# A change to a kernel

A Trainium2 kernel in raw Bass. Each change is traced through the code before it is run; then its result is given, and at the end why.

## The inputs

The reference program's inputs, by name, type and shape:

~~~text
L0_attn_x: float32 [4, 1024, 256]
L0_attn_Wq: float32 [256, 256]
L0_attn_Wk: float32 [256, 64]
L0_attn_Wv: float32 [256, 64]
L0_attn_Wo: float32 [256, 256]
L0_ffn_router_weight: float32 [16, 256]
L0_ffn_router_bias: float32 [16]
L0_ffn_w_gate: float32 [16, 128, 256]
L0_ffn_w_up: float32 [16, 128, 256]
L0_ffn_w_down: float32 [16, 256, 128]
~~~

## The kernel

This version passes the check below. Parts that the changes do not touch are left out, as marked.

~~~python
from contextlib import ExitStack
import concourse.bass as bass
from concourse import mybir
F32 = mybir.dt.float32
F32R = mybir.dt.float32r
BF16 = mybir.dt.bfloat16
ALU = mybir.AluOpType
ACT = mybir.ActivationFunctionType
AX_X = mybir.AxisListType.X
P = 128
BANK = 512
LN_EPS = 1e-5
ROUTED_SCALE = 2.5
NEG_INF = -1.0e9
Q_PARTS = (0, 0, 1, 1, 0, 2)
K_PARTS = (0, 1, 0, 1, 2, 0)
def build_layer(nc, x, wq, wk, wv, wo, wr, bias, wg, wu, wd, out):
    NB, SEQ, D = x.shape
    T = NB * SEQ
    NT = T // P
    KC = D // P
    KV = wk.shape[1]
    HD = 16
    NH = D // HD
    NG = KV // HD
    REP = NH // NG
    E, _, I = wg.shape
    EG, PG = 4, E // 4
    NBLK = T // BANK
    TB = BANK // P
    SCALE = float(HD) ** -0.5
    NPART = len(Q_PARTS)
    KROWS = NPART * HD
    NGRP = NB * NG
    KT = SEQ // P
# ... lines 36 to 61 stand in the diff
        ident = sb("ident", [P, P], F32)
        ident_bf = sb("ident_bf", [P, P], BF16)
        bias_sb = sb("bias_sb", [P, E], F32)
# ... lines 65 to 70 stand in the diff
        wa_lo = sb("wa_lo", [P, KC, WA], F32R, sa)
        wo_sb = sb("wo_sb", [P, KC, D], F32, sa)
        xn = sb("xn", [P, TB, D], F32, sa)
        stats = sb("stats", [P, NT, 6], F32, sa)
        mv = sb("mv", [P, NT, 2], F32, sa)
        var_eps = sb("var_eps", [P, NT], F32, sa)
        std = sb("std", [P, NT], F32, sa)
# ... lines 78 to 84 stand in the diff
        num_sb = sb("num_sb", [P, 2, KC, BANK], F32, sc)
        den_sb = sb("den_sb", [P, 2, KC, BANK], F32, sc)
# ... lines 87 to 117 stand in the diff
        h = [sb(f"h{p}", [P, BANK], F32, se) for p in range(2)]
        h_hi = [sb(f"h_hi{p}", [P, BANK], F32R, se) for p in range(2)]
        h_lo = [sb(f"h_lo{p}", [P, BANK], F32R, se) for p in range(2)]
# ... lines 121 to 124 left out
        consts = sem("consts")
        wa_hi_done, wa_lo_done = sem("wa_hi_done"), sem("wa_lo_done")
        ln_step = sem("ln_step")
        ve_done, std_done, xn_done = sem("ve_done"), sem("std_done"), sem("xn_done")
# ... lines 129 to 137 stand in the diff
        st_done, exp_done, pv_done = sem("st_done"), sem("exp_done"), sem("pv_done")
        o_done, o_stored = sem("o_done"), sem("o_stored")
        scores_done, route = sem("scores_done"), sem("route")
        attn_loaded = [sem("attn_loaded0"), sem("attn_loaded1")]
        rden_done, attn_done, ahi_done, alo_done = sem("rden_done"), sem("attn_done"), sem("ahi_done"), sem("alo_done")
        y_done, acc_done = sem("y_done"), sem("acc_done")
        we_loaded = [sem("we_loaded0"), sem("we_loaded1")]
        whi_done, wlo_done = sem("whi_done"), sem("wlo_done")
        g_done, u_done, silu_done = sem("g_done"), sem("u_done"), sem("silu_done")
        h_done, hhi_done, hlo_done = sem("h_done"), sem("hhi_done"), sem("hlo_done")
# ... lines 148 to 161 stand in the diff
                last = pe.matmul(psum, l, r, start=(i == 0), stop=(i == len(terms) - 1))
            return last
        block = ctx.enter_context(nc.Block())
        @block.sync
        def _(sp):
            for c in range(NBLK):
                sp.dma_start(X[:, TB * c:TB * (c + 1), :], x_t[:, TB * c:TB * (c + 1), :]).then_inc(x_loaded[c], 16)
# ... lines 169 to 231 stand in the diff
                             wg[bass.ds(e, 1), :, :].rearrange("e (k p) i -> p (e k) i", p=P)).then_inc(we_loaded[p], 16)
                sp.dma_start(w[:, KC * I:2 * KC * I].rearrange("p (k i) -> p k i", k=KC),
                             wu[bass.ds(e, 1), :, :].rearrange("e (k p) i -> p (e k) i", p=P)).then_inc(we_loaded[p], 16)
                sp.dma_start(w[:, 2 * KC * I:WE],
                             wd[bass.ds(e, 1), :, :].rearrange("e i d -> i (e d)")).then_inc(we_loaded[p], 16)
            load_attn(0)
# ... lines 238 to 261 stand in the diff
                               pattern=[[1, EG], [-1, EG]], channel_multiplier=0).then_inc(consts, 1)
            for n in range(NBLK):
# ... lines 264 to 285 stand in the diff
                if n >= 1:
                    pool.wait_ge(ahi_done, n)
# ... lines 288 to 290 left out
        def _(act):
# ... lines 292 to 304 left out
            for c in range(NBLK):
                if c + 1 < NBLK:
                    root(c + 1)
# ... lines 308 to 326 stand in the diff
            act.activation(scores[:, :, :], logits[:, :, :], ACT.Sigmoid).then_inc(scores_done, 1)
            def exps(n):
                for s in range(STEPS):
                    for r in range(REP):
                        u = REP * s + r
                        if r == 0:
                            act.wait_ge(pv_done, STEPS * n + s - 1 + PV0)
                        act.wait_ge(st_done, UNITS * n + u + 1)
# ... lines 335 to 344 stand in the diff
                act.activation(w_hi[p][:, :], w_raw[p][:, :], ACT.Copy).then_inc(whi_done, 1)
            def silu(k, par, first=False):
                act.wait_ge(g_done, k + 1)
                if not first:
                    act.wait_ge(h_done, k - 1)
                act.activation(act_g[par][:, :], banks[par][:, :], ACT.Silu).then_inc(silu_done, 1)
# ... lines 351 to 380 stand in the diff
                step[0] += 1
                dve.wait_ge(s, step[0])
            def ln_stats(c):
# ... lines 384 to 386 left out
                for t in tiles:
                    last = dve.bn_stats(stats[:, t, :], X[:, t, :])
# ... lines 389 to 393 left out
            def ln_apply(c):
# ... lines 395 to 402 left out
                for i in range(TB):
                    t = TB * c + i
                    if c >= 1:
                        dve.wait_ge(tp_done, 2 * (c - 1) + i // 2 + 1)
# ... lines 407 to 413 stand in the diff
            dve.wait_ge(wa_hi_done, 2)
# ... lines 415 to 467 stand in the diff
            c_lo, c_hi = choice[:, :, :, 0:PG:2], choice[:, :, :, 1:PG:2]
            pair_max = work1[:, :, 0:2 * EG].rearrange("p t (g e) -> p t g e", g=EG)
# ... lines 470 to 472 left out
            first, second, third = small[:, 0, :, :], small[:, 1, :, :], small[:, 2, :, :]
# ... lines 474 to 517 left out
            r_(dve.tensor_reduce(cnt[:, 0, :], above, AX_X, ALU.add))
            r_(dve.tensor_scalar(cnt[:, 0, :], cnt[:, 0, :], 1e-20, None, ALU.add))
# ... lines 520 to 542 stand in the diff
            def gated(k, par, first=False):
                dve.wait_ge(u_done, k + 1)
                dve.wait_ge(silu_done, k + 1)
                if not first:
                    dve.wait_ge(hhi_done, k - 1)
                    dve.wait_ge(hlo_done, k - 1)
                dve.tensor_tensor(h[par][:, :], banks[2 + par][:, :], act_g[par][:, :], ALU.mult).then_inc(h_done, 1)
# ... lines 550 to 565 stand in the diff
                        final = last and p == 1
# ... lines 567 to 577 stand in the diff
                for q in range(2 * c, 2 * c + 2):
                    if q >= 2:
                        pe.wait_ge(lo_done, q - 1)
                    for t in range(2):
                        pe.wait_ge(xn_done, 2 * q + t + 1)
                        for k in range(KC):
                            at = 2 * P * k + P * t
# ... lines 585 to 588 left out
            def project(c):
                sl = slice(BANK * c, BANK * (c + 1))
                pe.wait_ge(lo_done, 2 * c + 2)
                if c == 0:
                    pe.wait_ge(wa_lo_done, 2)
                for j in range(3):
                    if c >= 1:
                        pe.wait_ge(rest_done, 3 * (c - 1) + j + 1)
                    M = P if j < 2 else KV
                    lhs = [(wa_hi[:, k, P * j:P * j + M], wa_lo[:, k, P * j:P * j + M]) for k in range(KC)]
                    three(pe, banks[2 + j][0:M, :], lhs, [xT(k, sl) for k in range(KC)]).then_inc(qk_done, 1)
                if c >= 2:
                    pe.wait_ge(vr_read, 2 * (c - 1))
                for t in range(TB):
                    at = BANK * c + P * t
# ... lines 604 to 680 stand in the diff
                sl = slice(BANK * blk, BANK * (blk + 1))
                rhs = [xT(c, sl) for c in range(KC)]
                for m, (read, done) in enumerate(((silu_done, g_done), (h_done, u_done))):
                    if not first:
                        pe.wait_ge(read, k - 1)
                    at = KC * I * m
                    lhs = [(w_hi[p][:, at + I * c:at + I * (c + 1)], w_lo[p][:, at + I * c:at + I * (c + 1)]) for c in range(KC)]
# ... lines 688 to 705 stand in the diff
                        final = last and p == 1
                        if not (final and j == NBLK - 1):
                            if j == NBLK - 1:
# ... lines 709 to 719 stand in the diff
    import concourse.bacc as bacc
    from concourse.bass_utils import run_bass_kernel_spmd
# ... lines 722 to 734 left out
~~~

## The check

Each version is built for the chip and then run in the instruction-level simulator with its race detector on. The run must end, and the outputs must be finite and agree with the reference within bounds. A version can fail by a data race, a semaphore race, a deadlock, NaN or inf, wrong values, a read of memory that it has not written, or a refusal by the build. The simulator fills memory that was never written with NaN and refuses most reads of bytes that still belong to an earlier tile.

## Change 1, to the kernel above

~~~diff
--- before.py
+++ after.py
@@ -36,26 +36,29 @@
     QB = SEQ // BANK
     STEPS = QB * KT
     UNITS = STEPS * REP
-    MX_FIRST, MX_PER = 3, 6
+    PAIRS = REP * KT
+    MX_STEPS = 13
+    RING = 3
     WA = D + 2 * KV + E
     VR = KV + E
     WE = KC * I * 2 + D
     x_t = x.rearrange("b s d -> (b s) d").rearrange("(t p) d -> p t d", p=P)
     out_t = out.rearrange("b s d -> (b s) d").rearrange("(t p) d -> p t d", p=P)
-    q_parts = nc.dram_tensor("q_parts", [3, D, T], BF16, kind="Internal").ap()
-    k_parts = nc.dram_tensor("k_parts", [3, KV, T], BF16, kind="Internal").ap()
-    attn_num = nc.dram_tensor("attn_num", [D, T], F32, kind="Internal").ap()
-    attn_sum = nc.dram_tensor("attn_sum", [D, T], F32, kind="Internal").ap()
+    q_parts = nc.dram_tensor("q_parts", [3, NB * D, SEQ], BF16, kind="Internal").ap()
+    k_parts = nc.dram_tensor("k_parts", [3, NB * KV, SEQ], BF16, kind="Internal").ap()
+    attn_num = nc.dram_tensor("attn_num", [NB * D, SEQ], F32, kind="Internal").ap()
+    attn_sum = nc.dram_tensor("attn_sum", [NB * D, SEQ], F32, kind="Internal").ap()
     with ExitStack() as ctx:
         def sb(name, shape, dt, scope=ctx):
             return scope.enter_context(nc.sbuf_tensor(name, shape, dt))
         def sem(name):
             return ctx.enter_context(nc.semaphore(name))
-        banks = [ctx.enter_context(nc.psum_tensor(f"bank{i}", [P, BANK], F32)) for i in range(8)]
+        psum = ctx.enter_context(nc.psum_tensor("psum", [P, 8 * BANK], F32))
+        banks = [psum[:, BANK * i:BANK * (i + 1)] for i in range(8)]
         X = sb("X", [P, NT, D], F32)
         xT_hi = sb("xT_hi", [P, KC, T], F32R)
         xT_lo = sb("xT_lo", [P, KC, T], F32R)
-        V_all = sb("V_all", [P, NT, NG, 2 * HD], F32)
+        V_all = sb("V_all", [P, NGRP, KT, HD], F32)
         logits = sb("logits", [P, NT, E], F32)
         scores = sb("scores", [P, NT, E], F32)
         combine = sb("combine", [P, NT, E], F32)
@@ -65,6 +68,8 @@
         earlier = sb("earlier", [P, EG, EG], F32)
         wo_hi = sb("wo_hi", [P, KC, D], F32R)
         wo_lo = sb("wo_lo", [P, KC, D], F32R)
+        w_raw = [sb(f"w_raw{p}", [P, WE], F32) for p in range(2)]
+        cnt = sb("cnt", [P, 3, NT], F32)
         sa = ExitStack()
         wa = sb("wa", [P, KC, WA], F32, sa)
         wa_hi = sb("wa_hi", [P, KC, WA], F32R, sa)
@@ -78,7 +83,7 @@
         rstd0 = sb("rstd0", [P, NT], F32, sa)
         newton = sb("newton", [P, NT], F32, sa)
         rstd = sb("rstd", [P, NT], F32, sa)
-        part = [[sb(f"part{i}_{j}", [P, 2, BANK], BF16, sa) for j in range(3)] for i in range(3)]
+        part = [[sb(f"part{i}_{j}", [P, BANK], BF16, sa) for j in range(3)] for i in range(3)]
         rest = [sb(f"rest_{j}", [P, BANK], F32, sa) for j in range(3)]
         sa.close()
         sc = ExitStack()
@@ -87,31 +92,33 @@
         attn = sb("attn", [P, KC, BANK], F32, sc)
         attn_hi = sb("attn_hi", [P, KC, BANK], F32R, sc)
         attn_lo = sb("attn_lo", [P, KC, BANK], F32R, sc)
-        choice = sb("choice", [P, NT, EG, PG], F32, sc)
-        work1 = sb("work1", [P, NT, E], F32, sc)
-        work2 = sb("work2", [P, NT, E], F32, sc)
-        work3 = sb("work3", [P, NT, E], F32, sc)
-        top8 = sb("top8", [P, NT, 8], F32, sc)
-        gsc = sb("gsc", [P, NT, EG], F32, sc)
-        small = sb("small", [P, 4, NT, EG], F32, sc)
-        cnt = sb("cnt", [P, 3, NT], F32, sc)
         sc.close()
         sa2 = ExitStack()
-        hold = sb("hold", [P, 10700], F32, sa2)
+        hold = sb("hold", [P, 8200], F32, sa2)
         bb = ExitStack()
-        QS = [sb(f"QS{p}", [P, REP, SEQ], BF16, bb) for p in range(2)]
-        KS = [sb(f"KS{p}", [P, SEQ], BF16, bb) for p in range(2)]
-        V = [sb(f"V{p}", [P, KT, 2 * HD], F32, bb) for p in range(2)]
+        QS = [sb("QS0", [P, REP, SEQ], BF16, bb)]
+        KS = [sb(f"KS{p}", [P, SEQ], BF16, bb) for p in range(RING)]
+        V = [sb(f"V{p}", [P, KT, 2 * HD], F32, bb) for p in range(RING)]
         probs = [sb(f"probs{p}", [P, REP, BANK], F32, bb) for p in range(2)]
+        qmax = sb("qmax", [P, PAIRS], F32, bb)
+        mrest = sb("mrest", [P, PAIRS], F32, bb)
+        mparts = sb("mparts", [P, 3, PAIRS], BF16, bb)
+        mrows = sb("mrows", [3 * PAIRS, P], BF16, bb)
         O_sb = sb("O_sb", [P, QB, BANK], F32, bb)
-        umax = sb("umax", [P, UNITS], F32, bb)
-        qmax = sb("qmax", [P, UNITS // 2], F32, bb)
-        mrest = sb("mrest", [P, UNITS // 2], F32, bb)
-        mparts = sb("mparts", [P, 3, UNITS // 2], BF16, bb)
-        mrows = sb("mrows", [3 * UNITS // 2, P], BF16, bb)
+        b2 = ExitStack()
+        QS += [sb(f"QS{p}", [P, REP, SEQ], BF16, b2) for p in range(1, RING)]
+        b2.close()
+        rt = ExitStack()
+        choice = sb("choice", [P, NT, EG, PG], F32, rt)
+        work1 = sb("work1", [P, NT, E], F32, rt)
+        work2 = sb("work2", [P, NT, E], F32, rt)
+        work3 = sb("work3", [P, NT, E], F32, rt)
+        top8 = sb("top8", [P, NT, 8], F32, rt)
+        gsc = sb("gsc", [P, NT, EG], F32, rt)
+        small = sb("small", [P, 4, NT, EG], F32, rt)
+        rt.close()
         bb.close()
         se = ExitStack()
-        w_raw = [sb(f"w_raw{p}", [P, WE], F32, se) for p in range(2)]
         w_hi = [sb(f"w_hi{p}", [P, WE], F32R, se) for p in range(2)]
         w_lo = [sb(f"w_lo{p}", [P, WE], F32R, se) for p in range(2)]
         act_g = [sb(f"act_g{p}", [P, BANK], F32, se) for p in range(2)]
@@ -129,9 +136,10 @@
         tp_done, hi_done, lo_done = sem("tp_done"), sem("hi_done"), sem("lo_done")
         qk_done, vr_done, vr_read = sem("qk_done"), sem("vr_done"), sem("vr_read")
         p1_done, rest_done, p2_done, p3_done = sem("p1_done"), sem("rest_done"), sem("p2_done"), sem("p3_done")
-        parts_stored = [sem("parts_stored0"), sem("parts_stored1")]
-        stacks_loaded, negmax_loaded = sem("stacks_loaded"), sem("negmax_loaded")
-        v_loaded = [sem("v_loaded0"), sem("v_loaded1")]
+        parts_stored = sem("parts_stored")
+        stacks_loaded = [sem(f"stacks_loaded{p}") for p in range(RING)]
+        v_loaded = [sem(f"v_loaded{p}") for p in range(RING)]
+        negmax_loaded = sem("negmax_loaded")
         mx_done, mx_read = sem("mx_done"), sem("mx_read")
         chain = sem("chain")
         mparts_done, mT_done, mrows_done = sem("mparts_done"), sem("mT_done"), sem("mrows_done")
@@ -148,14 +156,16 @@
         stored = sem("stored")
         EXP0 = UNITS
         PV0 = 2
-        O0 = 2
+        O0 = 1
         def ring_before(u):
             if u >= 3:
                 return u - 2
             return max(v for v in range(UNITS) if v % 3 == u) + 1 - UNITS
-        def mx_units(step):
-            lo = (step - MX_FIRST) * MX_PER
-            return range(max(lo, 0), min(max(lo + MX_PER, 0), UNITS)) if step >= MX_FIRST else range(0)
+        def mx_pairs(step):
+            s0, s1 = min(step, MX_STEPS), min(step + 1, MX_STEPS)
+            return range(PAIRS * s0 // MX_STEPS, PAIRS * s1 // MX_STEPS)
+        def turn(k):
+            return k + (k + 1) // 2 if isinstance(k, int) and k < 2 * NBLK else k + NBLK
         def three(pe, psum, lhs, rhs):
             terms = [(l, r) for (lh, ll), (rh, rl) in zip(lhs, rhs) for l, r in ((lh, rh), (lh, rl), (ll, rh))]
             for i, (l, r) in enumerate(terms):
@@ -169,63 +179,53 @@
             for n in range(NBLK):
                 for j in range(3):
                     M = P if j < 2 else KV
-                    dst = q_parts[:, P * j:P * (j + 1), :] if j < 2 else k_parts
+                    dst, row = (q_parts, D * (n // 2) + P * j) if j < 2 else (k_parts, KV * (n // 2))
                     for i in range(3):
                         sp.wait_ge((p1_done, p2_done, p3_done)[i], 3 * n + j + 1)
-                        sp.dma_start(dst[i, :, BANK * n:BANK * (n + 1)],
-                                     part[i][j][0:M, n % 2, :]).then_inc(parts_stored[n % 2], 16)
-            def load_stacks(b, g, p):
-                q0, t0 = g * (REP * HD), b * SEQ
+                        sp.dma_start(dst[i, row:row + M, BANK * (n % 2):BANK * (n % 2 + 1)],
+                                     part[i][j][0:M, :]).then_inc(parts_stored, 16)
+            def load_stacks(m, p):
                 for s, (i, j) in enumerate(zip(Q_PARTS, K_PARTS)):
                     sp.dma_start(QS[p][HD * s:HD * (s + 1), :, :],
-                                 q_parts[i, bass.ds(q0, REP * HD), bass.ds(t0, SEQ)].rearrange("(h d) t -> d h t", d=HD)
-                                 ).then_inc(stacks_loaded, 16)
+                                 q_parts[i, bass.ds(m * (REP * HD), REP * HD), :].rearrange("(h d) t -> d h t", d=HD)
+                                 ).then_inc(stacks_loaded[p], 16)
                     sp.dma_start(KS[p][HD * s:HD * (s + 1), :],
-                                 k_parts[j, bass.ds(g * HD, HD), bass.ds(t0, SEQ)]).then_inc(stacks_loaded, 16)
-            def load_v(b, g, p):
-                sp.dma_start(V[p][:, :, :], V_all[:, bass.ds(b * KT, KT), bass.ds(g, 1), :].rearrange("p t g d -> p t (g d)")
+                                 k_parts[j, bass.ds(m * HD, HD), :]).then_inc(stacks_loaded[p], 16)
+            def load_v(m, p):
+                sp.dma_start(V[p][:, :, 0:HD], V_all[:, bass.ds(m, 1), :, :].rearrange("p m t d -> p (m t) d")
                              ).then_inc(v_loaded[p], 16)
-            def negmax(n, p):
-                sp.wait_ge(mrows_done, n + 1)
+            def negmax(m, p):
+                sp.wait_ge(mrows_done, m + 1)
                 sp.dma_start(QS[p][KROWS:KROWS + 3, :, :].rearrange("a h (t q) -> a (h t) q", q=P),
                              mrows[:, :]).then_inc(negmax_loaded, 16)
-            for p in range(2):
-                sp.wait_ge(parts_stored[p], 16 * 9 * NBLK // 2)
+            def next_loads(n, p):
+                sp.wait_ge(st_done, UNITS * n + UNITS)
+                sp.wait_ge(parts_stored, 16 * 9 * NBLK)
+                load_stacks(n + RING, p)
+                sp.wait_ge(pv_done, STEPS * n + STEPS + PV0)
+                sp.wait_ge(vr_read, 2 * NBLK)
+                load_v(n + RING, p)
+            sp.wait_ge(parts_stored, 16 * 9 * NBLK)
             sp.wait_ge(vr_read, 2 * NBLK)
-            sp.wait_ge(consts, 4)
-            load_stacks(0, 0, 0)
-            load_v(0, 0, 0)
-            sp.wait_ge(stacks_loaded, 16 * 2 * NPART)
-            load_stacks(0, 1, 1)
-            load_v(0, 1, 1)
+            for p in range(RING):
+                load_stacks(p, p)
+                load_v(p, p)
             negmax(0, 0)
-            def group_io(b, half, p, nb=None, nhalf=None, more_max=True):
-                n = b * NG + half * 2 + p
-                if more_max:
-                    negmax(n + 1, 1 - p)
-                if nb is not None:
-                    sp.wait_ge(st_done, UNITS * n + UNITS)
-                    for par in range(2):
-                        sp.wait_ge(parts_stored[par], 16 * 9 * NBLK // 2)
-                    load_stacks(nb, nhalf * 2 + p, p)
-                    sp.wait_ge(pv_done, STEPS * n + STEPS + PV0)
-                    sp.wait_ge(vr_read, 2 * NBLK)
-                    load_v(nb, nhalf * 2 + p, p)
-            with sp.Fori(0, NB - 1) as b:
-                for half in range(2):
-                    for p in range(2):
-                        group_io(b, half, p, b + half, 1 - half)
-            b = NB - 1
-            for p in range(2):
-                group_io(b, 0, p, b, 1)
-            group_io(b, 1, 0)
-            group_io(b, 1, 1, more_max=False)
-            sp.wait_ge(o_stored, 16 * 2 * REP * NGRP)
-            num_v = attn_num.rearrange("(k p) t -> p k t", p=P)
-            den_v = attn_sum.rearrange("(k p) t -> p k t", p=P)
+            with sp.Fori(0, NGRP // RING - 1) as i:
+                for p in range(RING):
+                    negmax(RING * i + p + 1, (p + 1) % RING)
+                    next_loads(RING * i + p, p)
+            for n in range(NGRP - 1 - RING, NGRP - 1):
+                negmax(n + 1, (n + 1) % RING)
+                if n + RING < NGRP:
+                    next_loads(n, n % RING)
+            num_v = attn_num.rearrange("(b k p) t -> b p k t", p=P, k=KC)
+            den_v = attn_sum.rearrange("(b k p) t -> b p k t", p=P, k=KC)
             def load_attn(n):
-                sp.dma_start(num_sb[:, n % 2, :, :], num_v[:, :, BANK * n:BANK * (n + 1)]).then_inc(attn_loaded[n % 2], 16)
-                sp.dma_start(den_sb[:, n % 2, :, :], den_v[:, :, BANK * n:BANK * (n + 1)]).then_inc(attn_loaded[n % 2], 16)
+                b, cols = n // 2, slice(BANK * (n % 2), BANK * (n % 2 + 1))
+                sp.wait_ge(o_stored, 16 * 2 * REP * NG * (b + 1))
+                sp.dma_start(num_sb[:, n % 2, :, :], num_v[b, :, :, cols]).then_inc(attn_loaded[n % 2], 16)
+                sp.dma_start(den_sb[:, n % 2, :, :], den_v[b, :, :, cols]).then_inc(attn_loaded[n % 2], 16)
             def load_expert(e, p):
                 w = w_raw[p]
                 sp.dma_start(w[:, 0:KC * I].rearrange("p (k i) -> p k i", k=KC),
@@ -238,24 +238,29 @@
             load_attn(1)
             load_expert(0, 0)
             load_expert(1, 1)
+            def refill(e, p):
+                sp.wait_ge(whi_done, e - 1)
+                sp.wait_ge(wlo_done, e - 1)
+                load_expert(e, p)
             for n in range(2, NBLK):
                 sp.wait_ge(attn_done, n - 1)
                 load_attn(n)
-            with sp.Fori(0, E // 2 - 1) as i:
+                if n <= 3:
+                    refill(n, n - 2)
+            with sp.Fori(2, E // 2) as i:
                 for p in range(2):
-                    sp.wait_ge(whi_done, 2 * i + p + 1)
-                    sp.wait_ge(wlo_done, 2 * i + p + 1)
-                    load_expert(2 * i + 2 + p, p)
+                    refill(2 * i + p, p)
             for n in range(NBLK):
-                sp.wait_ge(acc_done, NT + TB * ((E - 1) * NBLK + n + 1))
+                sp.wait_ge(acc_done, TB * (turn((E - 1) * NBLK + n) + 1))
                 sp.dma_start(out_t[:, TB * n:TB * (n + 1), :], X[:, TB * n:TB * (n + 1), :]).then_inc(stored, 16)
             sp.wait_ge(stored, 16 * NBLK)
         @block.gpsimd
         def _(pool):
             pool.memset(ident[:, :], 0.0).then_inc(consts, 1)
             pool.memset(earlier[:, :, :], 1.0).then_inc(consts, 1)
-            pool.memset(V_all[:, :, :, HD:2 * HD], 1.0).then_inc(consts, 1)
-            pool.wait_ge(consts, 3)
+            for p in range(RING):
+                pool.memset(V[p][:, :, HD:2 * HD], 1.0).then_inc(v_loaded[p], 16)
+            pool.wait_ge(consts, 2)
             pool.affine_select(out=ident[:, :], in_=ident[:, :], compare_op=ALU.not_equal, fill=1.0, base=0,
                                pattern=[[-1, P]], channel_multiplier=1).then_inc(consts, 1)
             pool.affine_select(out=earlier[:, :, :], in_=earlier[:, :, :], compare_op=ALU.is_gt, fill=0.0, base=0,
@@ -264,22 +269,18 @@
                 for j in range(3):
                     M = P if j < 2 else KV
                     u = 3 * n + j
-                    if n >= 2:
-                        pool.wait_ge(parts_stored[n % 2], 16 * 9 * (n // 2))
+                    if n >= 1:
+                        pool.wait_ge(parts_stored, 16 * 9 * n)
                     pool.wait_ge(p2_done, u + 1)
                     pool.wait_ge(rest_done, u + 1)
-                    pool.tensor_tensor(part[2][j][0:M, n % 2, :], rest[j][0:M, :], part[1][j][0:M, n % 2, :],
+                    pool.tensor_tensor(part[2][j][0:M, :], rest[j][0:M, :], part[1][j][0:M, :],
                                        ALU.subtract).then_inc(p3_done, 1)
-            def store(n, b, g):
+            with pool.Fori(0, NGRP) as n:
                 pool.wait_ge(o_done, 2 * n + 2 + O0)
                 for r in range(REP):
-                    rows = bass.ds(g * (REP * HD) + r * HD, HD)
                     for dst, at in ((attn_num, 2 * HD * r), (attn_sum, 2 * HD * r + HD)):
-                        pool.dma_start(dst[rows, bass.ds(b * SEQ, SEQ)],
-                                     O_sb[at:at + HD, :, :]).then_inc(o_stored, 16)
-            with pool.Fori(0, NB) as b:
-                for g in range(NG):
-                    store(b * NG + g, b, g)
+                        pool.dma_start(dst[bass.ds(n * (REP * HD) + r * HD, HD), :],
+                                       O_sb[at:at + HD, :, :]).then_inc(o_stored, 16)
             for n in range(NBLK):
                 pool.wait_ge(attn_loaded[n % 2], 32 * (n // 2 + 1))
                 pool.wait_ge(rden_done, n + 1)
@@ -308,19 +309,19 @@
                 for q in range(2 * c, 2 * c + 2):
                     act.wait_ge(tp_done, q + 1)
                     act.activation(xT_hi[:, :, 2 * P * q:2 * P * (q + 1)],
-                                   banks[q % 2][:, :].rearrange("p (k t) -> p k t", k=KC), ACT.Copy).then_inc(hi_done, 1)
+                                   banks[q % 2].rearrange("p (k t) -> p k t", k=KC), ACT.Copy).then_inc(hi_done, 1)
                 for j in range(3):
                     M = P if j < 2 else KV
                     u = 3 * c + j
-                    if c >= 2:
-                        act.wait_ge(parts_stored[c % 2], 16 * 9 * (c // 2))
+                    if c >= 1:
+                        act.wait_ge(parts_stored, 16 * 9 * c)
                     act.wait_ge(qk_done, u + 1)
-                    act.activation(part[0][j][0:M, c % 2, :], banks[2 + j][0:M, :], ACT.Copy).then_inc(p1_done, 1)
+                    act.activation(part[0][j][0:M, :], banks[2 + j][0:M, :], ACT.Copy).then_inc(p1_done, 1)
                     act.wait_ge(rest_done, u + 1)
-                    act.activation(part[1][j][0:M, c % 2, :], rest[j][0:M, :], ACT.Copy).then_inc(p2_done, 1)
+                    act.activation(part[1][j][0:M, :], rest[j][0:M, :], ACT.Copy).then_inc(p2_done, 1)
                 act.wait_ge(vr_done, c + 1)
                 vr = banks[5 + c % 2][:, 0:TB * VR].rearrange("p (t n) -> p t n", t=TB)
-                act.activation(V_all[:, TB * c:TB * (c + 1), :, 0:HD],
+                act.activation(V_all[:, NG * (c // 2):NG * (c // 2 + 1), TB * (c % 2):TB * (c % 2 + 1), :].rearrange("p g t d -> p t g d"),
                                vr[:, :, 0:KV].rearrange("p t (g d) -> p t g d", d=HD), ACT.Copy).then_inc(vr_read, 1)
                 act.activation(logits[:, TB * c:TB * (c + 1), :], vr[:, :, KV:VR], ACT.Copy).then_inc(vr_read, 1)
             act.wait_ge(vr_read, 2 * NBLK)
@@ -335,10 +336,10 @@
                         act.activation(probs[s % 2][:, r, :], banks[u % 3][:, :], ACT.Exp, scale=SCALE).then_inc(exp_done, 1)
             with act.Fori(0, NGRP) as n:
                 exps(n)
-            for n in range(NBLK):
+            def hi_of_attn(n):
                 act.wait_ge(attn_done, n + 1)
                 if n >= 1:
-                    act.wait_ge(y_done, 2 * n)
+                    act.wait_ge(y_done, 2 * turn(2 * n - 2) + 4)
                 act.activation(attn_hi[:, :, :], attn[:, :, :], ACT.Copy).then_inc(ahi_done, 1)
             def w_split(p, loads):
                 act.wait_ge(we_loaded[p], loads)
@@ -351,30 +352,34 @@
             def hi_of_h(k, par, first=False):
                 act.wait_ge(h_done, k + 1)
                 if not first:
-                    act.wait_ge(y_done, 2 * (k - 1) + 2 * NBLK)
+                    act.wait_ge(y_done, 2 * turn(k - 2) + 2)
                 act.activation(h_hi[par][:, :], h[par][:, :], ACT.Copy).then_inc(hhi_done, 1)
+            act.wait_ge(pv_done, STEPS * NGRP + PV0)
             w_split(0, 48)
             silu(0, 0, True)
             hi_of_h(0, 0, True)
-            def expert_pair(i, last):
+            def expert_pair(i, last=False, first=False):
                 for p in range(2):
                     for j in range(NBLK):
                         k = 2 * NBLK * i + NBLK * p + j
                         final = last and p == 1
                         if j == 1 and not final:
-                            act.wait_ge(y_done, 2 * (2 * NBLK * i + NBLK * p) + 2 * NBLK)
+                            act.wait_ge(y_done, 2 * turn(max(k - 2, 0) if first else k - 2) + 2)
                             w_split(1 - p, 48 * i + 48 * p + 48)
                         if not (final and j == NBLK - 1):
-                            silu(k + 1, (j + 1) % 2)
-                            hi_of_h(k + 1, (j + 1) % 2)
-            with act.Fori(0, E // 2 - 1) as i:
-                expert_pair(i, False)
-            expert_pair(E // 2 - 1, True)
+                            silu(k + 1, (j + 1) % 2, first and k == 0)
+                            hi_of_h(k + 1, (j + 1) % 2, first and k == 0)
+                        if first and j % 2 == 0:
+                            hi_of_attn(k // 2)
+            expert_pair(0, first=True)
+            with act.Fori(1, E // 2 - 1) as i:
+                expert_pair(i)
+            expert_pair(E // 2 - 1, last=True)
         @block.vector
         def _(dve):
             dve.memset(KS[0][KROWS:P, :], 1.0).then_inc(exp_done, EXP0)
             dve.memset(KS[1][KROWS:P, :], 1.0).then_inc(pv_done, PV0)
-            dve.memset(cnt[:, 0, :], 0.0).then_inc(o_done, O0)
+            dve.memset(KS[2][KROWS:P, :], 1.0).then_inc(o_done, O0)
             step = [0]
             def link(ins, s=ln_step):
                 ins.then_inc(s, 1)
@@ -407,7 +412,7 @@
                     dve.tensor_scalar(xn[:, i, :], X[:, t, :], mv[:, t, 0:1], rstd[:, t:t + 1],
                                       ALU.subtract, ALU.mult).then_inc(xn_done, 1)
             ln_stats(0)
-            dve.wait_ge(consts, 5)
+            dve.wait_ge(consts, 4)
             dve.tensor_copy(ident_bf[:, :], ident[:, :]).then_inc(consts, 1)
             ln_stats(1)
             ln_apply(0)
@@ -415,53 +420,54 @@
             dve.tensor_tensor(wa_lo[:, :, :], wa[:, :, :], wa_hi[:, :, :].bitcast(F32), ALU.subtract).then_inc(wa_lo_done, 1)
             dve.tensor_tensor(wo_lo[:, :, :], wo_sb[:, :, :], wo_hi[:, :, :].bitcast(F32), ALU.subtract).then_inc(wa_lo_done, 1)
             for c in range(NBLK):
+                for q in range(2 * c, 2 * c + 2):
+                    dve.wait_ge(hi_done, q + 1)
+                    cols = slice(2 * P * q, 2 * P * (q + 1))
+                    dve.tensor_tensor(xT_lo[:, :, cols], banks[q % 2].rearrange("p (k t) -> p k t", k=KC),
+                                      xT_hi[:, :, cols].bitcast(F32), ALU.subtract).then_inc(lo_done, 1)
                 if c + 2 < NBLK:
                     ln_stats(c + 2)
                 if c + 1 < NBLK:
                     ln_apply(c + 1)
-                for q in range(2 * c, 2 * c + 2):
-                    dve.wait_ge(hi_done, q + 1)
-                    cols = slice(2 * P * q, 2 * P * (q + 1))
-                    dve.tensor_tensor(xT_lo[:, :, cols], banks[q % 2][:, :].rearrange("p (k t) -> p k t", k=KC),
-                                      xT_hi[:, :, cols].bitcast(F32), ALU.subtract).then_inc(lo_done, 1)
                 for j in range(3):
                     M = P if j < 2 else KV
                     u = 3 * c + j
                     dve.wait_ge(p1_done, u + 1)
                     if c >= 1:
                         dve.wait_ge(p3_done, u - 2)
-                    dve.tensor_tensor(rest[j][0:M, :], banks[2 + j][0:M, :], part[0][j][0:M, c % 2, :],
+                    dve.tensor_tensor(rest[j][0:M, :], banks[2 + j][0:M, :], part[0][j][0:M, :],
                                       ALU.subtract).then_inc(rest_done, 1)
-            def maxima(n):
-                for u in range(UNITS):
-                    dve.wait_ge(mx_done, UNITS * n + u + 1)
-                    dve.tensor_reduce(umax[:, u:u + 1], banks[3 + u % 3][:, :], AX_X, ALU.max).then_inc(mx_read, 1)
-                dve.wait_ge(mx_read, UNITS * n + UNITS)
-                dve.tensor_reduce(qmax[:, :], umax[:, :].rearrange("p (q h) -> p q h", h=2), AX_X, ALU.max).then_inc(chain, 1)
-                dve.wait_ge(chain, 4 * n + 1)
+            def maxima(m, between=None):
+                for v in range(PAIRS):
+                    dve.wait_ge(mx_done, PAIRS * m + v + 1)
+                    at = BANK * (3 + 2 * (v % 2))
+                    dve.tensor_reduce(qmax[:, v:v + 1], psum[:, at:at + 2 * BANK], AX_X, ALU.max).then_inc(mx_read, 1)
+                    if between is not None and v == mx_pairs(KT)[-1]:
+                        output(between, 0)
+                dve.wait_ge(mx_read, PAIRS * m + PAIRS)
                 dve.tensor_scalar(mparts[:, 0, :], qmax[:, :], -1.0, None, ALU.mult).then_inc(chain, 1)
-                dve.wait_ge(chain, 4 * n + 2)
+                dve.wait_ge(chain, 3 * m + 1)
                 dve.scalar_tensor_tensor(out=mrest[:, :], in0=qmax[:, :], scalar=-1.0, in1=mparts[:, 0, :],
                                          op0=ALU.mult, op1=ALU.subtract).then_inc(chain, 1)
-                dve.wait_ge(chain, 4 * n + 3)
+                dve.wait_ge(chain, 3 * m + 2)
                 dve.tensor_copy(mparts[:, 1, :], mrest[:, :]).then_inc(chain, 1)
-                dve.wait_ge(chain, 4 * n + 4)
+                dve.wait_ge(chain, 3 * m + 3)
                 dve.tensor_tensor(mparts[:, 2, :], mrest[:, :], mparts[:, 1, :], ALU.subtract).then_inc(mparts_done, 1)
-                dve.wait_ge(mT_done, n + 1)
-                dve.wait_ge(negmax_loaded, 16 * n)
-                dve.tensor_copy(mrows[:, :], banks[5][0:3 * UNITS // 2, 0:P // 2].bitcast(BF16)).then_inc(mrows_done, 1)
-            def outputs(n):
-                for qb in range(QB):
-                    dve.wait_ge(pv_done, STEPS * n + KT * (qb + 1) + PV0)
-                    dve.wait_ge(o_stored, 16 * 2 * REP * n)
-                    dve.tensor_copy(O_sb[:, qb, :], banks[6 + qb][:, :]).then_inc(o_done, 1)
+                dve.wait_ge(mT_done, m + 1)
+                dve.wait_ge(negmax_loaded, 16 * m)
+                dve.tensor_copy(mrows[:, :], banks[3][0:3 * PAIRS, 0:P // 2].bitcast(BF16)).then_inc(mrows_done, 1)
+            def output(n, qb):
+                dve.wait_ge(pv_done, STEPS * n + KT * (qb + 1) + PV0)
+                dve.wait_ge(o_stored, 16 * 2 * REP * n)
+                dve.tensor_copy(O_sb[:, qb, :], banks[7]).then_inc(o_done, 1)
             maxima(0)
             with dve.Fori(0, NGRP - 1) as n:
-                maxima(n + 1)
-                outputs(n)
+                maxima(n + 1, n)
+                output(n, 1)
             step[0] = 0
             r_ = lambda ins: link(ins, route)
             dve.wait_ge(scores_done, 1)
+            dve.wait_ge(st_done, UNITS * (NGRP - 1))
             sc4 = scores[:, :, :].rearrange("p t (g e) -> p t g e", g=EG)
             b4 = bias_sb[:, :].rearrange("p (a g e) -> p a g e", a=1, g=EG).broadcast_to([P, NT, EG, PG])
             r_(dve.tensor_tensor(choice[:, :, :, :], sc4, b4, ALU.add))
@@ -520,23 +526,28 @@
             r_(dve.reciprocal(cnt[:, 2, :], cnt[:, 0, :]))
             r_(dve.tensor_scalar(cnt[:, 2, :], cnt[:, 2, :], ROUTED_SCALE, None, ALU.mult))
             r_(dve.tensor_tensor(combine[:, :, :], above, cnt[:, 2, :].unsqueeze(2).broadcast_to([P, NT, E]), ALU.mult))
-            outputs(NGRP - 1)
+            output(NGRP - 1, 0)
+            output(NGRP - 1, 1)
             def inverse(n):
                 dve.wait_ge(attn_loaded[n % 2], 32 * (n // 2 + 1))
                 dve.reciprocal(den_sb[:, n % 2, :, :], den_sb[:, n % 2, :, :]).then_inc(rden_done, 1)
-            inverse(0)
-            for n in range(NBLK):
+            def lo_of_attn(n):
                 dve.wait_ge(ahi_done, n + 1)
                 if n >= 1:
-                    dve.wait_ge(y_done, 2 * n)
+                    dve.wait_ge(y_done, 2 * turn(2 * n - 2) + 4)
                 dve.tensor_tensor(attn_lo[:, :, :], attn[:, :, :], attn_hi[:, :, :].bitcast(F32), ALU.subtract).then_inc(alo_done, 1)
-                if n + 1 < NBLK:
-                    inverse(n + 1)
+            def y(turns, t):
+                return banks[4 + 2 * (turns % 2) + t // 2][:, D * (t % 2):D * (t % 2 + 1)]
+            added = {}
+            def add_attn(n):
+                r = turn(2 * n) + 1
                 for t in range(TB):
-                    dve.wait_ge(y_done, 2 * n + t // 2 + 1)
+                    dve.wait_ge(y_done, 2 * r + t // 2 + 1)
+                    if n in added:
+                        dve.wait_ge(acc_done, TB * added[n] + t + 1)
                     xt = X[:, TB * n + t, :]
-                    dve.tensor_tensor(xt, banks[4 + 2 * (n % 2) + t // 2][:, D * (t % 2):D * (t % 2 + 1)], xt,
-                                      ALU.add).then_inc(acc_done, 1)
+                    dve.tensor_tensor(xt, y(r, t), xt, ALU.add).then_inc(acc_done, 1)
+                added[n] = r
             def w_split(p, count):
                 dve.wait_ge(whi_done, count)
                 dve.tensor_tensor(w_lo[p][:, :], w_raw[p][:, :], w_hi[p][:, :].bitcast(F32), ALU.subtract).then_inc(wlo_done, 1)
@@ -550,16 +561,23 @@
                 dve.wait_ge(hhi_done, k + 1)
                 dve.tensor_tensor(h_lo[par][:, :], h[par][:, :], h_hi[par][:, :].bitcast(F32), ALU.subtract).then_inc(hlo_done, 1)
             def add_expert(k, j, e):
+                r = turn(k)
                 for t in range(TB):
-                    dve.wait_ge(y_done, 2 * NBLK + 2 * k + t // 2 + 1)
-                    dve.wait_ge(acc_done, TB * k + t + 1)
+                    dve.wait_ge(y_done, 2 * r + t // 2 + 1)
+                    if not isinstance(k, int):
+                        dve.wait_ge(acc_done, TB * r + t - TB)
+                    elif j in added:
+                        dve.wait_ge(acc_done, TB * added[j] + t + 1)
                     tile = TB * j + t
-                    dve.scalar_tensor_tensor(out=X[:, tile, :], in0=banks[4 + 2 * (j % 2) + t // 2][:, D * (t % 2):D * (t % 2 + 1)],
+                    dve.scalar_tensor_tensor(out=X[:, tile, :], in0=y(r if isinstance(r, int) else j, t),
                                              scalar=combine[:, tile, bass.ds(e, 1)], in1=X[:, tile, :],
                                              op0=ALU.mult, op1=ALU.add).then_inc(acc_done, 1)
+                if isinstance(r, int):
+                    added[j] = r
+            inverse(0)
             w_split(0, 1)
             gated(0, 0, True)
-            def expert_pair(i, last):
+            def expert_pair(i, last=False, first=False):
                 for p in range(2):
                     for j in range(NBLK):
                         k = 2 * NBLK * i + NBLK * p + j
@@ -567,11 +585,21 @@
                         if j == 1 and not final:
                             w_split(1 - p, 2 * i + p + 2)
                         if not (final and j == NBLK - 1):
-                            gated(k + 1, (j + 1) % 2)
+                            gated(k + 1, (j + 1) % 2, first and k == 0)
+                        if first and j % 2 == 0:
+                            lo_of_attn(k // 2)
+                        if first and j % 2 == 1 and k // 2 + 1 < NBLK:
+                            inverse(k // 2 + 1)
                         add_expert(k, j, 2 * i + p)
-            with dve.Fori(0, E // 2 - 1) as i:
-                expert_pair(i, False)
-            expert_pair(E // 2 - 1, True)
+                        if first and j % 2 == 0:
+                            add_attn(k // 2)
+            expert_pair(0, first=True)
+            added.clear()
+            with dve.Fori(1, E // 2 - 1) as i:
+                expert_pair(i)
+            for j in range(NBLK):
+                added[j] = turn((E - 3) * NBLK + j)
+            expert_pair(E // 2 - 1, last=True)
         @block.tensor
         def _(pe):
             def transposes(c):
@@ -604,77 +632,74 @@
                     rhs = [(wa_hi[:, k, D + KV:WA], wa_lo[:, k, D + KV:WA]) for k in range(KC)]
                     last = three(pe, banks[5 + c % 2][:, VR * t:VR * (t + 1)], [xT(k, slice(at, at + P)) for k in range(KC)], rhs)
                 last.then_inc(vr_done, 1)
-            pe.wait_ge(consts, 6)
+            pe.wait_ge(consts, 5)
             transposes(0)
             for c in range(NBLK):
+                project(c)
                 if c + 1 < NBLK:
                     transposes(c + 1)
-                project(c)
-            def max_unit(n, p, u):
-                hq, half = u // 2, u % 2
-                head, qt = hq // KT, hq % KT
-                if isinstance(n, int) and n == 0:
-                    if u >= 3:
-                        pe.wait_ge(mx_read, ring_before(u))
-                else:
-                    pe.wait_ge(mx_read, UNITS * n + ring_before(u))
-                pe.matmul(banks[3 + u % 3][:, :], QS[p][0:KROWS, head, P * qt:P * (qt + 1)],
-                          KS[p][0:KROWS, BANK * half:BANK * (half + 1)], start=True, stop=True).then_inc(mx_done, 1)
-            def turn_maxima(n):
-                pe.wait_ge(mparts_done, n + 1)
-                pe.transpose(banks[5][0:3 * UNITS // 2, 0:P // 2].bitcast(BF16),
+            def max_pair(m, p, v):
+                head, qt = v // KT, v % KT
+                if not isinstance(m, int) or m > 0 or v >= 2:
+                    pe.wait_ge(mx_read, PAIRS * m + v - 1)
+                    if v == 0:
+                        pe.wait_ge(mrows_done, m)
+                for half in range(2):
+                    last = pe.matmul(banks[3 + 2 * (v % 2) + half], QS[p][0:KROWS, head, P * qt:P * (qt + 1)],
+                                     KS[p][0:KROWS, BANK * half:BANK * (half + 1)], start=True, stop=True)
+                last.then_inc(mx_done, 1)
+            def turn_maxima(m):
+                pe.wait_ge(mparts_done, m + 1)
+                pe.transpose(banks[3][0:3 * PAIRS, 0:P // 2].bitcast(BF16),
                              mparts[:, :, :].rearrange("p a q -> p (a q)"), ident_bf[:, :]).then_inc(mT_done, 1)
-            def values(n, p, s):
-                qb, kt = s // KT, s % KT
+            def values(n, i, p, s):
+                kt = s % KT
                 pe.wait_ge(exp_done, UNITS * n + REP * (s + 1) + EXP0)
                 if kt == 0:
-                    pe.wait_ge(o_done, 2 * n + qb - 1 + O0)
+                    pe.wait_ge(o_done, 2 * n + s // KT + O0)
                 if s == 0:
-                    pe.wait_ge(v_loaded[p], 8 * n - 8 * p + 16)
+                    pe.wait_ge(v_loaded[p], 16 * i + 32)
                 for r in range(REP):
-                    last = pe.matmul(banks[6 + qb][2 * HD * r:2 * HD * (r + 1), :], V[p][:, kt, :], probs[s % 2][:, r, :],
+                    last = pe.matmul(banks[7][2 * HD * r:2 * HD * (r + 1), :], V[p][:, kt, :], probs[s % 2][:, r, :],
                                      start=(kt == 0), stop=(kt == KT - 1))
                 last.then_inc(pv_done, 1)
-            def attend(n, p, more):
+            def attend(n, i, p, more=True):
+                p1, i1 = (p + 1) % RING, i + (p + 1) // RING
+                if more:
+                    pe.wait_ge(stacks_loaded[p1], 16 * 2 * NPART * i1 + 16 * 2 * NPART)
+                pe.wait_ge(negmax_loaded, 16 * n + 16)
                 for s in range(STEPS):
                     qb, kt = s // KT, s % KT
-                    mx = list(mx_units(s)) if more else []
-                    if mx and mx[0] == 0:
-                        pe.wait_ge(stacks_loaded, 16 * 2 * NPART * n + 16 * 2 * NPART * 2)
+                    mx = list(mx_pairs(s)) if more else []
                     for r in range(REP):
                         u = REP * s + r
-                        if u == 0:
-                            pe.wait_ge(negmax_loaded, 16 * n + 16)
                         pe.wait_ge(exp_done, UNITS * n + ring_before(u) + EXP0)
-                        pe.matmul(banks[u % 3][:, :], KS[p][0:KROWS + 3, P * kt:P * (kt + 1)],
+                        pe.matmul(banks[u % 3], KS[p][0:KROWS + 3, P * kt:P * (kt + 1)],
                                   QS[p][0:KROWS + 3, r, BANK * qb:BANK * (qb + 1)], start=True, stop=True).then_inc(st_done, 1)
-                        if mx and r < 3:
-                            max_unit(n + 1, 1 - p, mx.pop(0))
+                        if mx and r >= 1:
+                            max_pair(n + 1, p1, mx.pop(0))
                         if r == 2 and s > 0:
-                            values(n, p, s - 1)
-                    for u in mx:
-                        max_unit(n + 1, 1 - p, u)
+                            values(n, i, p, s - 1)
                     if more and s == STEPS - 2:
                         turn_maxima(n + 1)
-                values(n, p, STEPS - 1)
-            pe.wait_ge(stacks_loaded, 16 * 2 * NPART)
-            for u in range(UNITS):
-                max_unit(0, 0, u)
+                values(n, i, p, STEPS - 1)
+            pe.wait_ge(stacks_loaded[0], 16 * 2 * NPART)
+            for v in range(PAIRS):
+                max_pair(0, 0, v)
             turn_maxima(0)
-            with pe.Fori(0, NGRP // 2 - 1) as i:
-                for p in range(2):
-                    attend(2 * i + p, p, True)
-            attend(NGRP - 2, 0, True)
-            attend(NGRP - 1, 1, False)
-            pe.wait_ge(o_done, 2 * NGRP + O0)
-            for n in range(NBLK):
+            with pe.Fori(0, NGRP // RING) as i:
+                for p in range(RING):
+                    attend(RING * i + p, i, p)
+            attend(NGRP - 1, NGRP // RING, 0, False)
+            def project_attn(n):
                 pe.wait_ge(alo_done, n + 1)
+                r = turn(2 * n) + 1
                 for t in range(TB):
-                    if n >= 2 and t % 2 == 0:
-                        pe.wait_ge(acc_done, TB * (n - 2) + t + 2)
+                    if r >= 2 and t % 2 == 0:
+                        pe.wait_ge(acc_done, TB * (r - 2) + t + 2)
                     lhs = [(attn_hi[:, k, P * t:P * (t + 1)], attn_lo[:, k, P * t:P * (t + 1)]) for k in range(KC)]
                     rhs = [(wo_hi[:, k, :], wo_lo[:, k, :]) for k in range(KC)]
-                    last = three(pe, banks[4 + 2 * (n % 2) + t // 2][:, D * (t % 2):D * (t % 2 + 1)], lhs, rhs)
+                    last = three(pe, banks[4 + 2 * (r % 2) + t // 2][:, D * (t % 2):D * (t % 2 + 1)], lhs, rhs)
                     if t % 2:
                         last.then_inc(y_done, 1)
             def gate_up(k, blk, p, par, first=False):
@@ -688,18 +713,21 @@
                     three(pe, banks[2 * m + par][:, :], lhs, rhs).then_inc(done, 1)
             def down(k, j, p):
                 pe.wait_ge(hlo_done, k + 1)
+                r = turn(k)
                 for t in range(TB):
-                    if t % 2 == 0:
-                        pe.wait_ge(acc_done, TB * k + NT - 2 * TB + t + 2)
+                    if t % 2 == 0 and not (isinstance(r, int) and r < 2):
+                        pe.wait_ge(acc_done, TB * r - 2 * TB + t + 2)
                     sl = slice(P * t, P * (t + 1))
                     at = 2 * KC * I
-                    last = three(pe, banks[4 + 2 * (j % 2) + t // 2][:, D * (t % 2):D * (t % 2 + 1)],
+                    par = r % 2 if isinstance(r, int) else j % 2
+                    last = three(pe, banks[4 + 2 * par + t // 2][:, D * (t % 2):D * (t % 2 + 1)],
                                  [(h_hi[j % 2][:, sl], h_lo[j % 2][:, sl])], [(w_hi[p][:, at:WE], w_lo[p][:, at:WE])])
                     if t % 2:
                         last.then_inc(y_done, 1)
+            pe.wait_ge(o_done, 2 * NGRP + O0)
             pe.wait_ge(wlo_done, 1)
             gate_up(0, 0, 0, 0, True)
-            def expert_pair(i, last):
+            def expert_pair(i, last=False, first=False):
                 for p in range(2):
                     for j in range(NBLK):
                         k = 2 * NBLK * i + NBLK * p + j
@@ -709,11 +737,14 @@
                                 pe.wait_ge(wlo_done, 2 * i + p + 2)
                                 gate_up(k + 1, 0, 1 - p, 0)
                             else:
-                                gate_up(k + 1, j + 1, p, (j + 1) % 2)
+                                gate_up(k + 1, j + 1, p, (j + 1) % 2, first and k == 0)
                         down(k, j, p)
-            with pe.Fori(0, E // 2 - 1) as i:
-                expert_pair(i, False)
-            expert_pair(E // 2 - 1, True)
+                        if first and j % 2 == 0:
+                            project_attn(k // 2)
+            expert_pair(0, first=True)
+            with pe.Fori(1, E // 2 - 1) as i:
+                expert_pair(i)
+            expert_pair(E // 2 - 1, last=True)
 def kernel(L0_attn_x, L0_attn_Wq, L0_attn_Wk, L0_attn_Wv, L0_attn_Wo, L0_ffn_router_weight, L0_ffn_router_bias,
            L0_ffn_w_gate, L0_ffn_w_up, L0_ffn_w_down):
     import numpy as np
~~~

### Trace

1. Hunks in order.
   - Constants: `PAIRS = REP*KT`, `MX_STEPS = 13`, `RING = 3`. DRAM scratch becomes per-batch rows. One `psum` tensor is sliced into `banks`. `V_all` becomes `[P, NGRP, KT, HD]`.
   - SBUF: `w_raw` and `cnt` move to the permanent scope; `part` loses its parity. Routing buffers move to scope `rt`, after `b2` (QS1, QS2) closes. QS, KS and V become rings of three.
   - Semaphores: one `parts_stored`, and `stacks_loaded` and `v_loaded` per slot; `O0 = 1`; `turn(k)` is added.
   - SP: loads by group m, `next_loads`, `load_attn` per batch, `refill`.
   - Pool: ones are set in `V[p]`; stores run in one loop.
   - ACT, DVE, PE: pair maxima over two banks, O in bank 7 alone, and the attention projection interleaved with expert pair 0.

2. Shapes. `Q_PARTS` gives NPART 6 and KROWS 96. j<2 covers D in P-wide parts, so D=256, KC=2, NH=16. `2*HD*r` must fit 128 partitions and `r == 2` is used, so REP=4, NG=4, KV=64. `n // 2` with SEQ columns of 2*BANK gives SEQ=1024, KT=8, QB=2, STEPS=16, UNITS=64, PAIRS=32. The old `Fori(0, NB-1)` leaves NB open. `negmax` writes 3 rows from 3*PAIRS=96 rows, as `3*UNITS//2`=96 did.

3. Does the ring cover every group? NGRP=4*NB. PE runs `Fori(0, NGRP // RING)` with 3 each, then `attend(NGRP-1, NGRP//RING, 0, False)`. This needs NGRP ≡ 1 mod 3, so NB=1, 4, 7. NB=4 gives 16 groups and NBLK=8, and `NT`=32. SP's Fori has 4 trips (n=0..11), loading groups 3..14. The tail is n=12,13,14: n=12 loads group 15 into slot 0; n=13 and 14 only do `negmax(14)`, `negmax(15)`. For NB=4 the counts fit. The inputs give NB=4 (`L0_attn_x` is [4, 1024, 256]).

4. Max pair schedule. `mx_pairs(step)` gives 32*s//13 .. 32*(s+1)//13, at most 3 pairs. Positions r=1,2,3 pop up to three, so none is left over. Pair 31 falls in step 12; `turn_maxima` runs at step 14. A pair v uses banks 3,4 or 5,6; the wait `mx_read >= PAIRS*m + v - 1` releases pair v-2. At v=0 it asks 32m-1, which covers pair 30 of the previous group, in banks 3,4. v=1 asks 32m, covering pair 31. `mrows_done >= m` protects bank 3, used by the transpose. The transpose waits `mparts_done`, after all reads. Closed.

5. A `tensor_reduce` over `psum[:, at:at+1024]` spans two banks, one VectorE read of PSUM. The Trainium skill says TRN2 reads multiple PSUM banks with one instruction. PE's next write to those banks waits on `mx_read`. Closed.

6. DVE and PE on bank 7. `values` at kt=0 waits `o_done >= 2n + s//KT + 1`. n=0, s=0 asks 1 (the KS[2] memset). s=8 asks 2, needing `output(0,0)`. DVE does `output(n,0)` when v equals `mx_pairs(8)[-1]`: 32*9//13=22, so v=21. `output` needs `pv_done >= 16n+8+2`, that is values for s=0..7, emitted in step 8 at r=2 after the pairs of r=1 and r=2. `mx_pairs(8)` is range(19,22): v=19 at r=1, v=20 at r=2 before values(7), v=21 at r=3. Values(7) does not need v=21. DVE reduces 21, then output(n,0). PE's v=22,23 at step 9 r=1 and r=2 use freed banks: v=22 needs `mx_read` 21 (pair 20), v=23 needs pair 21, which is reduced before output. values(8) at step 9 needs `output(n,0)`, which waits on pv and, through `o_stored`, on the stores of group n-1. No cycle.

7. `output(n,1)` comes after maxima(n+1). It needs values(15), which PE emits at the end of attend. Maxima's tail needs `mT_done` from step 14, then `mrows`. PE step 15 waits only exp. Then attend(n+1) waits `negmax_loaded`. `dve.wait_ge(negmax_loaded, 16*m)` needs the previous load, which SP issues in order. SP order: negmax(n+1), then next_loads(n), which waits `st_done` for all of group n and `pv_done` for all of group n. PE's step-14 turn in attend(n) feeds negmax(n+1), so there is no cycle. The next trip's negmax(n+2) comes from attend(n+1). In SP's queue it waits for the loads of next_loads(n) to be issued, not completed. Good.

8. Is the QS slot free for negmax? negmax(m) writes rows 96..98 of slot m%3, last read by the score matmuls of group m-3, ordered by `st_done` waits in next_loads(m-3). KS rows 96+ are ones from the memsets.

   These memsets signal exp_done, pv_done and o_done. PE's first maxima use rows 0..95 only, and the score matmul waits `exp_done`. At u=0, `ring_before(0)`= 64-2... max v with v%3==0 is 63, +1-64 = 0, so exp_done>=64 needs the KS[0] memset. KS[1] and KS[2] memsets are ordered for PE through pv and o_done, since values(0) waits o_done≥1; exps wait `pv_done` 16n+s-1+2, ≥1, from the KS[1] memset. Good: ACT's exp then feeds PE.

   pv_done jumps by 2; the s=0 exp asks 1. s=2 asks 3, so values 0 done. OK.

9. Aliasing of the memsets. KS, QS0 and V lie in scope bb above `hold` (8200 floats), meant to clear sa. The old hold was 10700 floats; sa shrank only by the `part` parity: 9 tensors × 512 × 2 B = 9216 B = 2304 floats. Also `sc` is smaller but is closed before. w_raw and cnt moved below, shifting all bases equally. 10700-2304=8396, so 8200 uses 196 floats more of old slack.

   Sum sa: WA=256+128+E. With E=16 or 32, KC=2: wa, wa_hi, wa_lo = 3*2*(384+E); wo_sb 512; xn 4*256=1024; stats 32*6=192; mv 64; five [P,NT] = 160; part 9*256=2304; rest 1536. Total for E=16: 2400+512+1024+192+64+160+2304+1536=8192. That is ≤8200. E=32 gives 8288, over. The close fit and the old slack (8192+2304=10496 ≤10700; E=32 gives 10592) do not settle E by itself. `newton`, `rstd0`, `rstd`, `std`, `var_eps` are the five counted.

10. If E=32, 88 floats of `rest_2` overlap QS0, whose first loads wait all `parts_stored`, hence p3_done and rest reads. QS0 is 4*1024*2 B=8192 B, so KS0 lies far above. The overlap would be ordered through `parts_stored`. Closed either way.

11. V ones: pool memsets of `V[p][:, :, 16:32]` increment `v_loaded[p]` by 16; `values` waits 16*i+32 at group 3i+p: memset plus i+1 loads. The DMA writes columns 0..15 only, disjoint. V lies above hold. Closed.

12. The `rt` reuse of QS1/QS2: `dve.wait_ge(st_done, UNITS*(NGRP-1))` covers groups 0..14; slot 1 last serves 13 and slot 2 serves 14. Group 15 uses slot 0, below b2. The routing buffers total 4*512+256+128+512=2944 floats at E=16 (11776 B) within 16384 B. Maxima reads of QS1/2 precede in PE order. Closed.

13. `se` reuses bb, now w_hi, w_lo and so on from sa2's end. ACT waits `pv_done` for all groups before `w_split(0,48)` writes w_hi. Does w_hi in `se` overlap O_sb or routing? `sa2` is not printed as closed; its close may stand in lines left out (121 to 124). `sc` buffers (num_sb 2048, den_sb 2048, attn, attn_hi, attn_lo 1024 each = 7168 floats) lie inside hold's 8200, clear of bb. `num_sb` loads while QS is still in use, so this is required. O_sb is read by pool's stores; `se` writes could hit O_sb or `rt` buffers. `se` at E=16, I=128: WE=768; w_hi 1536, w_lo 1536, act_g 1024, h 1024, h_hi 1024, h_lo 1024 = 7168 floats. bb: QS0 2048, KS 3*512, V 3*256, probs 2*2048 = 8448 floats before qmax and O_sb. So se ends at 7168, below O_sb. w_hi and w_lo cover QS0, KS and part of V; probs begins at 4352. All are PE reads, finished by pv_done. Routing starts after O_sb. Closed.

14. DVE writing w_lo waits whi_done, after ACT's wait. act_g over probs: after all exps on ACT. Fine. mx PSUM banks: gate_up writes banks 0..3 and `down` 4..7; PE waits `o_done >= 2*NGRP+1` first, so bank 7 is read, and the last maxima were read earlier.

15. Loads of w_raw: permanent now, issued after `load_attn(1)`, no alias. load_attn(0) waits `o_stored >= 16*8*4*(b+1)`. num_sb in sc overlaps sa, all dead after parts_stored and vr_read. Is an intermediate o_stored count ambiguous? Group 4's stores need O_sb written, which waits `o_stored >= 128*n`, so counts cannot mix across groups. 128*4=512 means batch 0 complete. Closed.

16. Order of turns. turn(k)=k+(k+1)//2 for k<16: 0,2,3,5,6,8...; attention at turn(2n)+1 = 1,4,7,...; the last, 22, precedes turn(15)=23. k=16 gives 24. PE emits down(k), then project_attn for even k: the sequence is contiguous. DVE mirrors: add_expert then add_attn. Bank parity r%2; in the loop, 2*NBLK*i+... + 8 has the parity of j. Good.

17. DVE/ACT/PE cycle at k=0: ACT does silu(1), hi_of_h(1), hi_of_attn(0). DVE does gated(1), lo_of_attn(0), add_expert(0), add_attn(0). PE does gate_up(1), down(0), project_attn(0). hi_of_h(1) with first skips its wait. Pool's attn needs rden from inverse(0), done early. k=1: DVE inverse(1) then add_expert; silu(2) needs h_done 1. Pool for n≥1 waits ahi_done n; alo on the hidden side reads attn before pool overwrites it (line 288 left out).

   attn_hi(1) at k=2 waits y_done 2*turn(0)+4=4, i.e. turn 1. hi_of_h(3) before it waits 2*turn(1)+2=6, turn 2, which PE emits at k=1. Good.

18. ACT w_split at j=1, pair 0: k=1, `turn(max(-1,0))`=0, wait 2; writes w_hi[1], unread so far. k=9: turn(7)=11, wait 24, down(7) done, the last reader of w_hi[0]. Symbolic: turn(k-2)=k-2+8, consistent; at i=1, k=17, k-2=15 → 23 both ways.

19. SP refill: n=2 waits attn_done 1, load_attn, refill(2,0) waits whi_done≥1. n=3's refill(3,1) waits whi≥2 (ACT at k=1). n=4 waits attn_done 3. attn_done 3 needs attention 2 loaded at n=2 and rden(3), before k=4; silu for k≤8 needs only w_hi[0]. The loop starts at expert 4, waiting whi 3, from k=9, which needs expert 2 loaded. No block.

20. acc waits: PE asks TB*(r-2)+t+2; final out waits TB*(turn(E*8-1)+1). In DVE the loop waits `TB*r+t-TB`: for r, X tile last added at r-8; TB*(r-1)+t is far later and equals increments already issued in queue order, the previous one at TB*r+t issued. At i=1, block 7: r=31, fine. In the last pair, `added[j]=turn((E-3)*NBLK+j)`, that is expert E-3, while the latest update came from expert E-2's predecessor: expert E-2 is the first of the last pair, preceded by E-3. Correct.

21. Phase A reorder: PE now does project(0), then transposes(1). project(c) waits lo_done 2c+2; DVE does lo(c), then ln_apply(c+1), then rest. transposes(1) needs xn_done from ln_apply(1), whose tp_done waits cover block 0. ACT's root(c+1) at block start needs ve from ln_stats(c+1); ln_stats(1) precedes. DVE lo(0) needs ACT hi(0) after root(1). Good. Bank 2+j rewrite waits rest_done. `consts`: two memsets, two selects = 4, ident_bf = 5; DVE waits 4, PE 5, pool 2. Closed.

22. DRAM race on `parts_stored`: part reuse waits 16*9*n with one semaphore. Block n's stores are issued only after block n's p1, which waits 144*n, but part j's p1_done only follows the wait, so no block n increments mix in early. Closed.

23. Nothing has failed. The riskiest access is the routing buffers over QS1/QS2, closed by `dve.wait_ge(st_done, UNITS * (NGRP - 1))`; residual doubt lies in omitted lines and the race detector's strictness. The forecast is that it passes.

Verdict before the run: it passes the check (chance of passing: 73 in 100).

### Result

The version passed the check.

## Why change 1 passed

A near version failed with a data race:

~~~text
PsumBankConflict: PSUM bank conflict (core 0): PE WRITE(psum) and the earlier DVE READ(psum) both use PSUM bank 7, partitions 0-31, and nothing orders them: the earlier instruction is DVE instruction #250 and engine PE is only synchronized with DVE instructions through #249.
Prior Instruction I-2261 : DVE TensorCopy wait:S[o_stored]>=R[DVE_tmp_2258] out=[dt.float32@O_sb_set:[[1024, 128], [1, 512]]] in=[dt.float32@psum_set+3584:[[4096, 128], [1, 512]]]  update:S[o_done]++1
[cut]
~~~

From that version to this one:

~~~diff
--- before.py
+++ after.py
@@ -657,5 +657,5 @@
                 pe.wait_ge(exp_done, UNITS * n + REP * (s + 1) + EXP0)
                 if kt == 0:
-                    pe.wait_ge(o_done, 2 * n + s // KT - 1 + O0)
+                    pe.wait_ge(o_done, 2 * n + s // KT + O0)
                 if s == 0:
                     pe.wait_ge(v_loaded[p], 16 * i + 32)
~~~

The easiest place to break was the attention accumulator. The old kernel alternated `banks[6 + qb]`; this one accumulates every half in `banks[7]`, so PE may start a half only after DVE has copied the previous one out.

`o_done` starts at `O0 = 1`, from the `KS[2]` memset. Before half qb of group n, 2n+qb copies exist, so the full count is 2n+qb+1. That is what `pe.wait_ge(o_done, 2 * n + s // KT + O0)` asks.

The near version kept the `- 1`, which fits two alternating banks. At s=8 it asks 2n+1, a value reached before `output(n, 0)`. The message shows an unordered PE write on bank 7, partitions 0-31, against a DVE TensorCopy from `psum_set+3584` (7*512) to the start of `O_sb`, with PE synchronized one DVE instruction short. The `O_sb` offset and the register wait point to `output(n, 0)` inside the loop. The PE side, which is not named, is likely the r=0 matmul of s=8.

The rule comes from the message and from the Trainium skill's PSUM page: PE and DVE need ordering per bank and quadrant. The stricter wait makes no cycle: `output(n, 0)` follows the reduction of pair 21, and PE's pairs 22 and 23 need only pairs 20 and 21.

On a chip. No chip run of this version is shown, and a pass in the simulator leaves that open.

The trace in hindsight. The forecast was right. Step 6 decided it: it counted 1 at s=0 and 2 at s=8 and showed no cycle.

False details: step 13, "cover QS0, KS and part of V": w_hi and w_lo take 3072 floats, which is QS0, KS0 and KS1. Step 14, "act_g over probs": act_g ends at 4096, probs starts at 4352. Step 19, "silu for k≤8 needs only w_hi[0]": k=8 is expert 1 and uses w_hi[1]; the bound is 7. Step 20, "last added at r-8": for k=16, r=24 and expert 1's add was turn 12.

Steps 9 and 12 assumed E, and step 13 an I of 128; the printed inputs give NB=4, E=16 and I=128. Steps 13 and 17 leaned on left-out lines. The pass shows no fault there at the sizes that ran in the simulator, but it does not show those sizes.

To carry over. When an accumulator that alternated between two PSUM banks is reduced to one, recount the writer's wait: it must cover the copy of the immediately preceding use, and the reader's copy must not sit behind work that this wait blocks.
